# A change to a kernel

A Trainium2 kernel in Tile. Each change is traced through the code before it is run; then its result is given, and at the end why.

## The inputs

The reference program's inputs, by name, type and shape:

~~~text
L0_attn_x: float32 [4, 1024, 256]
L0_attn_w_qkv: float32 [768, 256]
L0_attn_w_proj: float32 [256, 256]
L0_attn_b_proj: float32 [256]
L0_attn_q_gamma: float32 [16]
L0_attn_q_beta: float32 [16]
L0_attn_k_gamma: float32 [16]
L0_attn_k_beta: float32 [16]
L0_ffn_w_gate: int32 [768, 256]
L0_ffn_w_up: int32 [768, 256]
L0_ffn_w_down: int32 [256, 768]
L1_attn_w_qkv: float32 [256, 768]
L1_attn_w_out: float32 [256, 256]
L1_attn_head_scales: float32 [8]
L1_ffn_norm_weight: float32 [256]
L1_ffn_router_weight: float32 [16, 256]
L1_ffn_router_bias: float32 [16]
L1_ffn_fc1_weight: float32 [12, 1024, 256]
L1_ffn_fc1_bias: float32 [12, 1024]
L1_ffn_fc2_weight: float32 [12, 256, 1024]
L1_ffn_fc2_bias: float32 [12, 256]
L1_ffn_constant_vectors: float32 [2, 256]
~~~

## The kernel

This version passes the check below. Parts that the changes do not touch are left out, as marked.

~~~python
from contextlib import ExitStack
import numpy as np
import concourse.bass as bass
import concourse.tile as tile
from concourse import mybir
from concourse._compat import with_exitstack
from concourse.masks import make_identity
F32 = mybir.dt.float32
BF16 = mybir.dt.bfloat16
I32 = mybir.dt.int32
AF = mybir.ActivationFunctionType
ALU = mybir.AluOpType
AX = mybir.AxisListType
PSUM = bass.MemoryType.PSUM
DRAM = bass.MemoryType.DRAM
P = 128
B, S, C = 4, 1024, 256
N = B * S
NT = N // P
TB = S // P
H0, D0, G0 = 16, 16, 4
H1, D1, G1 = 8, 32, 2
FF0 = 768
# ... lines 24 to 26 left out
NCOL = NSLOT // P
# ... lines 28 to 30 left out
def postln_layers_kernel(ctx: ExitStack, tc: tile.TileContext, a: dict, out: bass.AP):
    nc = tc.nc
    const = ctx.enter_context(tc.tile_pool(name="const", bufs=1))
    dram = ctx.enter_context(tc.tile_pool(name="dram", bufs=1, space=DRAM))
# ... lines 35 to 41 left out
    neg_half = const.tile([P, 1], F32, name="neg_half")
    nc.gpsimd.memset(neg_half, -0.5)
# ... lines 44 to 49 left out
    x_d = dram.tile([N, C], F32, name="x_d")
    xn_d = dram.tile([N, C], F32, name="xn_d")
    x_rows = x_d.rearrange("(p t) d -> p t d", t=NT)
    xn_rows = xn_d.rearrange("(p t) d -> p t d", t=NT)
    lg = const.tile([P, NT, E], F32, name="lg")
    def transpose_to(dst, src, pool, name):
        n = dst.shape[1]
        pt = pool.tile([P, 512], F32, tag="m", name=name)
        for i in range(n):
            nc.tensor.transpose(pt[:, i * P : (i + 1) * P], src(i), ident)
        nc.any.tensor_copy(dst, pt[:, : n * P].rearrange("p (n q) -> p n q", n=n))
    def inv_std(work, var, n, name):
        rs = work.tile([P, n], F32, tag="rstd", bufs=4, name=f"rs_{name}")
        nc.gpsimd.tensor_scalar(rs, var, 1e-5, None, ALU.add)
        nc.gpsimd.tensor_tensor(rs, rs, neg_half.to_broadcast([P, n]), ALU.pow)
        return rs
    def normalise(x, mean, rs):
        nc.vector.tensor_scalar(x, x, mean, rs, ALU.subtract, ALU.mult)
    with ExitStack() as main:
        ps_big = main.enter_context(tc.tile_pool(name="ps_big", bufs=3, space=PSUM))
        ps_av = main.enter_context(tc.tile_pool(name="ps_av", bufs=1, space=PSUM))
# ... lines 71 to 77 stand in the diff
            return ps_m.tile([P, 512], F32, tag="m", name=name)
        def load_xin(b, j, name):
            t = act.tile([P, 2, 256], F32, tag="xin", bufs=2, name=f"xin{name}_{b}_{j}")
            lo = b * S + j * 256
            nc.sync.dma_start(t, a["xT"][:, lo : lo + 256].rearrange("(c p) n -> p c n", p=P))
            return t
        w0 = wp.tile([P, 2, 3 * C], F32, name="w0")
        for c in range(2):
            nc.sync.dma_start(w0[:, c], a["w0qkv"][c * P : (c + 1) * P, :])
        cosT = act.tile([P, TB, D0], F32, tag="tmp", bufs=2, name="cosT")
        nc.scalar.dma_start(cosT, a["cos"].rearrange("(t p) d -> p t d", p=P))
        sinT = act.tile([P, TB, D0], F32, tag="tmp", bufs=2, name="sinT")
        nc.scalar.dma_start(sinT, a["sin"].rearrange("(t p) d -> p t d", p=P))
        gam = act.tile([P, 2, D0], F32, tag="avs", bufs=2, name="gam")
        nc.scalar.dma_start(gam.rearrange("p s d -> p (s d)"), a["gamma"].partition_broadcast(P))
        bet = act.tile([P, 2, D0], F32, tag="avs", bufs=2, name="bet")
        nc.scalar.dma_start(bet.rearrange("p s d -> p (s d)"), a["beta"].partition_broadcast(P))
        wsum0 = act.tile([P, 32], F32, tag="hT", bufs=1, name="wsum0")
        for c in range(2):
            w3 = w0[:, c, 0 : 2 * C].rearrange("p (h d) -> p h d", h=32)
            nc.vector.tensor_reduce(wsum0, w3, AX.X, ALU.add)
            nc.vector.tensor_scalar_mul(wsum0, wsum0, -1.0 / D0)
            nc.vector.tensor_tensor(w3, w3, wsum0.unsqueeze(2).to_broadcast([P, 32, D0]), ALU.add)
        half = D0 // 2
        swaps = ((slice(0, half), slice(half, D0)), (slice(half, D0), slice(0, half)))
        gc, gs, bt = [], [], []
        for s in range(2):
            k = float(D0) ** -0.5 if s == 0 else 1.0
            c_, s_, b_ = [wp.tile([P, TB, D0], F32, name=f"rope_{n}_{s}") for n in ("gc", "gs", "bt")]
            x_ = act.tile([P, TB, D0], F32, tag="tmpz", bufs=1, name=f"rope_x_{s}")
            for dst, vec, m in ((c_, gam, k * D0**0.5), (b_, bet, k)):
                nc.vector.tensor_tensor(dst, cosT, vec[:, s : s + 1, :].to_broadcast([P, TB, D0]), ALU.mult)
                nc.vector.tensor_scalar_mul(dst, dst, m)
            for dst, vec, m in ((s_, gam, k * D0**0.5), (x_, bet, k)):
                for to, of in swaps:
                    nc.vector.tensor_tensor(
                        dst[:, :, to], sinT[:, :, to], vec[:, s : s + 1, of].to_broadcast([P, TB, half]), ALU.mult
                    )
                nc.vector.tensor_scalar_mul(dst, dst, m)
            nc.vector.tensor_tensor(b_, b_, x_, ALU.add)
            gc.append(c_)
            gs.append(s_)
            bt.append(b_)
        tokq = []
        for i in range(2):
            tok = act.tile([P, TB, 4, 32], F32, name=f"tokq_{i}")
            nc.gpsimd.memset(tok, 0.0)
            tokq.append(tok)
        tokk = act.tile([P, TB, 4, 32], F32, name="tokk")
        nc.vector.memset(tokk, 0.0)
        nc.vector.memset(tokk[:, :, :, 16:17], 1.0)
        va0 = act.tile([P, TB, H0, 32], F32, name="va0")
# ... lines 130 to 133 left out
        def project_qk(b, pr, first=False):
            def piece(j, big):
                if j == 0:
                    heads[b, pr] = (
                        act.tile([P, TB, 2, 8, D0], F32, tag="xr", bufs=1, name=f"xr_{b}_{pr}"),
                        act.tile([P, TB, 2, 8], F32, tag="ss", bufs=1, name=f"ss_{b}_{pr}"),
                    )
                xr, ss = heads[b, pr]
                xin = load_xin(b, j, f"k{pr}")
                ps = bank(f"qk0_{b}_{pr}_{j}", big)
                for i in range(2):
                    for c in range(2):
                        nc.tensor.matmul(
                            ps[:, i * 256 : (i + 1) * 256],
                            xin[:, c, i * P : (i + 1) * P],
                            w0[:, c, pr * 256 : (pr + 1) * 256],
                            start=c == 0,
                            stop=c == 1,
# ... lines 152 to 174 stand in the diff
                xin = load_xin(b, j, "v")
                ps = bank(f"v0_{b}_{j}", big)
                for i in range(2):
                    for c in range(2):
                        nc.tensor.matmul(
                            ps[:, i * 256 : (i + 1) * 256],
                            xin[:, c, i * P : (i + 1) * P],
                            w0[:, c, 512:768],
                            start=c == 0,
                            stop=c == 1,
                        )
                nc.scalar.copy(va0[:, 2 * j : 2 * j + 2, :, 0:D0], ps.rearrange("p (t h d) -> p t h d", t=2, h=H0))
            return [lambda big, j=j: piece(j, big) for j in range(4)]
        class Maxima:
            def __init__(self, b, g, engines):
# ... lines 190 to 214 stand in the diff
                for i in range(4):
                    nc.tensor.transpose(
                        pt[:, i * P : (i + 1) * P], src[:, 4 * u + i].rearrange("p h d -> p (h d)"), ident
                    )
                nc.scalar.copy((self.kT if s else self.qT)[:, u * 512 : (u + 1) * 512], pt)
            def pair(self, i, hp):
                t, u = i // 2, i % 2
                sc = ps_big.tile([P, 2, 512], F32, tag="big", name=f"mx0_{self.b}_{self.g}_{t}_{u}_{hp}")
                for j in range(2):
                    r = slice(64 * hp + 32 * j, 64 * hp + 32 * j + 32)
# ... lines 225 to 227 left out
                        self.kT[r, u * 512 : (u + 1) * 512],
                        start=True,
                        stop=True,
                    )
# ... lines 232 to 243 stand in the diff
            def pair(self, i, hp):
                qb, kt = i // 8, i % 8
                sc = ps_big.tile([P, 2, 512], F32, tag="big", name=f"sc0_{self.b}_{self.g}_{i}_{hp}")
                for j in range(2):
                    r = slice(64 * hp + 32 * j, 64 * hp + 32 * j + 32)
# ... lines 249 to 260 left out
            def values(self, i):
# ... lines 262 to 264 left out
                for h in range(4):
                    nc.tensor.matmul(
# ... lines 267 to 270 left out
                        stop=kt == TB - 1,
                    )
                if kt == TB - 1:
                    self.avs[qb] = act.tile([P, 512], F32, tag="avs", bufs=2, name=f"avs0_{self.b}_{self.g}_{qb}")
                    nc.scalar.copy(self.avs[qb], self.av)
            def unload(self, qb, big=False):
                pt = bank(f"pto_{self.b}_{self.g}_{qb}", big)
                for t in range(4):
                    nc.tensor.transpose(pt[:, t * P : (t + 1) * P], self.avs[qb][:, t * P : (t + 1) * P], ident)
                p4 = pt.rearrange("p (t h d) -> p t h d", t=4, h=4)
                rc = act.tile([P, 4, 4], F32, tag="rc", bufs=2, name=f"rc_{self.b}_{self.g}_{qb}")
                nc.vector.reciprocal(rc, p4[:, :, :, D0])
                nc.vector.tensor_tensor(
                    self.oq[:, 4 * qb : 4 * qb + 4, 64 * self.g : 64 * self.g + 64].rearrange(
                        "p t (h d) -> p t h d", h=4
                    ),
                    p4[:, :, :, 0:D0],
                    rc.unsqueeze(3).to_broadcast([P, 4, 4, D0]),
                    ALU.mult,
                )
        xs = {}
        def load_x(b):
# ... lines 293 to 301 stand in the diff
            x, mv = xs[b, t], mvs[b]
            nc.vector.tensor_tensor(x, ps, x, ALU.add)
            st = act.tile([P, 6], F32, tag="bnst", bufs=4, name=f"st_{name}_{b}_{t}")
# ... lines 305 to 313 stand in the diff
                if c == 0:
                    oTs[h] = act.tile([P, 2, 512], F32, tag="hT", bufs=1, name=f"oT{name}_{b}_{h}")
                pt = bank(f"pt{name}_{b}_{h}_{c}", big)
                for i in range(4):
                    nc.tensor.transpose(
                        pt[:, i * P : (i + 1) * P], oqs[b][:, 4 * h + i, c * P : (c + 1) * P], ident
                    )
                nc.scalar.copy(oTs[h][:, c, :], pt)
            def project(j, big):
                ps = bank(f"pp{name}_{b}_{j}", big)
                for i in range(2):
                    q = slice((2 * j + i) % 4 * P, ((2 * j + i) % 4 + 1) * P)
# ... lines 326 to 330 left out
                    add_residual(b, 2 * j + i, ps[:, i * 256 : (i + 1) * 256], name)
            out = []
            for h in range(2):
                out += [lambda big, h=h, c=c: turn(h, c, big) for c in range(2)]
# ... lines 335 to 340 stand in the diff
                for i in range(2):
                    o = (2 * c + i) * P
                    nc.tensor.transpose(pt[:, o : o + P], xs[b, 2 * j + i][:, c * P : (c + 1) * P], ident)
            nc.scalar.copy(d.rearrange("p c n -> p (c n)"), pt)
            return d
        def ffn0(b):
            xT, hT = {}, {}
            def turn(j, big):
                xT[j] = turn_x(b, j, "f", big)
            def gate_up(j, f, big):
                if f == 0:
                    hT[j] = act.tile([P, FF0 // P, 256], F32, tag="hT", bufs=1, name=f"hT_{b}_{j}")
                ps = bank(f"gu_{b}_{j}_{f}", big)
                for i, w in enumerate((wg, wu)):
                    for c in range(2):
                        nc.tensor.matmul(
                            ps[:, i * 256 : (i + 1) * 256],
                            w[:, c, f * P : (f + 1) * P],
                            xT[j][:, c, :],
                            start=c == 0,
                            stop=c == 1,
                        )
                sg = act.tile([P, 256], F32, tag="sg", bufs=1, name=f"sg_{b}_{j}_{f}")
                nc.scalar.activation(sg, ps[:, 0:256], AF.Tanh, scale=0.5)
                nc.vector.scalar_tensor_tensor(sg, sg, 1.0, ps[:, 0:256], ALU.add, ALU.mult)
                nc.vector.tensor_tensor(hT[j][:, f, :], ps[:, 256:512], sg, ALU.mult)
            def down(j, i, big):
                dn = bank(f"dn_{b}_{j}_{i}", big)
                for f in range(FF0 // P):
                    nc.tensor.matmul(
                        dn[:, :C],
                        hT[j][:, f, i * P : (i + 1) * P],
                        wd[:, f, :],
                        start=f == 0,
                        stop=f == FF0 // P - 1,
                    )
                add_residual(b, 2 * j + i, dn[:, :C], "f")
            out = [lambda big: turn(0, big)]
            for j in range(4):
                out += [lambda big, j=j, f=f: gate_up(j, f, big) for f in range(FF0 // P)]
                if j < 3:
                    out.append(lambda big, j=j: turn(j + 1, big))
# ... lines 383 to 389 stand in the diff
                for i in range(2):
                    st = act.tile([P, 6], F32, tag="bnst", bufs=4, name=f"st_r_{b}_{j}_{i}")
                    nc.vector.bn_stats(st, xs[b, 2 * j + i])
# ... lines 393 to 418 stand in the diff
                        )
                nc.vector.tensor_tensor(
                    lg[:, t0 : t0 + 2, :],
                    pl[:, : 2 * E].rearrange("p (t e) -> p t e", t=2),
# ... lines 423 to 429 stand in the diff
            def turn(j, big):
                if j == 0:
                    for g in range(G1):
                        qTs[b, g] = act.tile([P, S], F32, tag="q1", bufs=G1, name=f"qT1_{b}_{g}")
                        kTs[b, g] = act.tile([P, S], F32, tag="k1", bufs=G1, name=f"kT1_{b}_{g}")
                    va1[b] = act.tile([P, TB, C], F32, tag="va1", bufs=1, name=f"va1_{b}")
                xT[j] = turn_x(b, j, "a", big)
            def piece(j, s, big):
                ps = bank(f"p1_{b}_{j}_{s}", big)
                for i in range(2):
                    for c in range(2):
                        if s == 2:
                            lhs, rhs = xT[j][:, c, i * P : (i + 1) * P], w1v[:, c, :]
                        else:
                            lhs, rhs = (w1qf, w1k)[s][:, c, i * P : (i + 1) * P], xT[j][:, c, :]
                        nc.tensor.matmul(ps[:, i * 256 : (i + 1) * 256], lhs, rhs, start=c == 0, stop=c == 1)
                if s == 2:
                    nc.scalar.copy(va1[b][:, 2 * j : 2 * j + 2, :].rearrange("p t c -> p (t c)"), ps)
                else:
                    for g in range(G1):
                        to = (qTs, kTs)[s][b, g][:, j * 256 : (j + 1) * 256]
                        nc.scalar.copy(to, ps[:, g * 256 : (g + 1) * 256])
            out = []
            for j in range(4):
                out.append(lambda big, j=j: turn(j, big))
                out += [lambda big, j=j, s=s: piece(j, s, big) for s in range(3)]
            return out
        mx_units = [(t, u) for t in range(TB) for u in range(1 + t // 4)]
        sc_units = [(qb, kt) for qb in range(2) for kt in range(4 * qb + 4)]
        class Maxima1:
            def __init__(self, b, g):
                self.b, self.g = b, g
                self.part = act.tile([P, TB, 2, 4], F32, tag="part", bufs=3, name=f"part1_{b}_{g}")
                self.nmT = act.tile([P, S], BF16, tag="nmT", bufs=2, name=f"nmT_{b}_{g}")
            def unit(self, i):
# ... lines 465 to 469 left out
                    ps_big.tile([P, 2, 512], F32, tag="big", name=f"mx1_{self.b}_{self.g}_{t}_{u}_{hp}")
                    for hp in range(2)
                ]
                for h in range(4):
                    r = slice(32 * h, 32 * h + 32)
# ... lines 475 to 484 left out
                for hp in range(2):
                    nc.vector.tensor_reduce(
                        self.part[:, t, u, 2 * hp : 2 * hp + 2], scs[hp][:, :, :n], AX.X, ALU.max, negate=True
                    )
            def split(self, u):
                ts = slice(4 * u, 4 * u + 4)
                m = self.part[:, ts, 0, :]
# ... lines 492 to 497 left out
            def turn(self, u):
                pt = ps_big.tile([P, 2 * S], BF16, tag="big", name=f"ptm_{self.b}_{self.g}_{u}")
                for i in range(4):
                    nc.tensor.transpose(
                        pt[:, i * P : (i + 1) * P], nm3[:, i].rearrange("p h d -> p (h d)"), ident_h
                    )
                nc.vector.tensor_copy(self.nmT[:, u * 512 : (u + 1) * 512], pt[:, :512])
        class Attend1:
            def __init__(self, m, oq):
                self.m, self.oq, self.b, self.g, self.pes, self.avs = m, oq, m.b, m.g, {}, {}
            def scores(self, i):
# ... lines 509 to 511 left out
                    ps_big.tile([P, 2, 512], F32, tag="big", name=f"sc1_{self.b}_{self.g}_{i}_{hp}")
# ... lines 513 to 527 left out
                for hp in range(2):
# ... lines 529 to 541 left out
                    pes.append(pe)
# ... lines 543 to 566 left out
            def unload(self, qb):
                pt = ps_big.tile([P, 2, 512], F32, tag="big", name=f"pto1_{self.b}_{self.g}_{qb}")
                for k in range(2):
                    for t in range(4):
                        q = slice(t * P, (t + 1) * P)
                        nc.tensor.transpose(pt[:, k, q], self.avs[qb, k][:, q], ident)
                p5 = pt.rearrange("p k (t h d) -> p k t h d", t=4, h=4)
                rc = act.tile([P, 4, 4], F32, tag="rc", bufs=2, name=f"rc1_{self.b}_{self.g}_{qb}")
                nc.vector.reciprocal(rc, p5[:, 1, :, :, 0])
                nc.vector.tensor_tensor(
                    self.oq[:, 4 * qb : 4 * qb + 4, P * self.g : P * self.g + P].rearrange(
                        "p t (h d) -> p t h d", h=4
                    ),
                    p5[:, 0],
                    rc.unsqueeze(3).to_broadcast([P, 4, 4, D1]),
                    ALU.mult,
                )
        groups = {}
        oq0, oq1, ends = {}, {}, {}
        both_pool = (nc.gpsimd, nc.gpsimd)
        def first_units(b):
            oq0[b] = act.tile([P, TB, C], F32, tag="oq", bufs=2, name=f"oq0_{b}")
            last = None
            for g in range(G0):
                n = 4 * b + g
                at = Attend(groups[n], oq0[b])
                mx = groups.get(n + 1)
                for i in range(16):
                    for hp in range(2):
                        exp = at.pair(i, hp)
                        red = mx.pair(i, 1 - hp) if mx is not None else None
                        exp()
                        if red is not None:
                            red()
                        if hp == 0:
                            if i > 0:
# ... lines 603 to 622 stand in the diff
            def end(big):
                last.unload(1, big)
            ends[b] = end
        def second_units(b):
            oq1[b] = act.tile([P, TB, C], F32, tag="oq", bufs=2, name=f"oq1_{b}")
            now = Maxima1(b, 0)
            for i in range(12):
# ... lines 630 to 632 left out
                if i == 5:
                    now.turn(0)
                if i == 11:
                    now.split(1)
                yield
            last = None
            for g in range(G1):
                nxt = Maxima1(b, g + 1) if g + 1 < G1 else None
                at = Attend1(now, oq1[b])
                for i in range(12):
                    at.scores(i)
                    if i > 0:
                        at.values(i - 1)
                    elif last is not None:
                        last.values(11)
                    if i == 1:
                        now.turn(1)
                        if last is not None:
                            last.unload(1)
                    if nxt is not None:
# ... lines 653 to 655 left out
                        if i == 5:
                            nxt.turn(0)
                        if i == 11:
                            nxt.split(1)
                    if i == 6:
                        at.unload(0)
                    yield
                last, now = at, nxt
            last.values(11)
            last.unload(1)
        def weave(units, n, pieces, big, mid=(), at=0):
# ... lines 667 to 672 stand in the diff
                    continue
                left = len(pieces)
                while left and (done < total * (u + 1) // n):
                    pieces.pop(0)(big)
# ... lines 677 to 687 stand in the diff
        b0p = wp.tile([P, C], F32, name="b0p")
        nc.scalar.dma_start(b0p, a["b0p"].partition_broadcast(P))
        w0p = wp.tile([P, 2, C], F32, name="w0p")
# ... lines 691 to 703 stand in the diff
        w1k = wp.tile([P, 2, C], F32, name="w1k")
        nc.scalar.dma_start(w1k, a["w1k"].rearrange("(c p) f -> p c f", p=P))
        w1v = wp.tile([P, 2, C], F32, name="w1v")
        nc.scalar.dma_start(w1v, a["w1v"].rearrange("(c p) f -> p c f", p=P))
        w1o = wp.tile([P, 2, C], F32, name="w1o")
        nc.scalar.dma_start(w1o, a["w1o"].rearrange("(c p) f -> p c f", p=P))
        dirs = wp.tile([P, H1, 3], F32, name="dirs")
        nc.scalar.dma_start(dirs.rearrange("p h d -> p (h d)"), a["dirs"].partition_broadcast(P))
# ... lines 712 to 721 stand in the diff
            nc.vector.tensor_scalar_mul(w1q[:, c], w1q[:, c], float(D1) ** -0.5)
            nc.vector.tensor_tensor(w1q[:, c, :, 0:3], w1q[:, c, :, 0:3], wdir, ALU.add)
        wr = wp.tile([P, 2, E], F32, name="wr")
        nc.scalar.dma_start(wr, a["wr"].rearrange("(c p) e -> p c e", p=P))
        rb = wp.tile([P, E], F32, name="rb")
# ... lines 727 to 757 stand in the diff
                second_units(b - 1), 36, first_end(b) + project_qk(b + 1, 1) + project_v(b + 1) + ffn[:cut], True
            )
            weave(
                first_units(b + 1),
                64,
# ... lines 763 to 774 stand in the diff
    mw = ctx.enter_context(tc.tile_pool(name="mw", bufs=1))
    mo = ctx.enter_context(tc.tile_pool(name="mo", bufs=1))
    def load_expert(e):
        f1 = mw.tile([P, 2, FF1], F32, tag="f1", bufs=2, name=f"f1_{e}")
        nc.sync.dma_start(f1, a["fc1"][e].rearrange("(c p) f -> p c f", p=P))
        f2 = mw.tile([P, FF1 // P, C], F32, tag="f2", bufs=2, name=f"f2_{e}")
        nc.scalar.dma_start(f2, a["fc2"][e].rearrange("(c p) f -> p c f", p=P))
        return f1, f2
    cv = mw.tile([P, 2, C], F32, name="cv")
# ... lines 784 to 786 left out
    b2 = mw.tile([P, EM, C], F32, name="b2")
    nc.sync.dma_start(b2.rearrange("p e c -> p (e c)"), a["b2"].partition_broadcast(P))
    loaded = [load_expert(0)]
    before = mw.tile([P, P], F32, name="before")
# ... lines 791 to 796 left out
    eidx_i = mw.tile([P, E], I32, name="eidx_i")
# ... lines 798 to 800 left out
    tok_i = mw.tile([P, NT], I32, name="tok_i")
    nc.gpsimd.iota(tok_i, pattern=[[1, NT]], base=0, channel_multiplier=NT)
    trash_i = mw.tile([P, 1], I32, name="trash_i")
# ... lines 804 to 809 left out
    zeros = mw.tile([P, C], F32, name="zeros")
    nc.gpsimd.memset(zeros, 0.0)
    zeros_i = mw.tile([P, NCOL + 1], I32, name="zeros_i")
    nc.gpsimd.memset(zeros_i, 0)
    tabs = []
    for j in range(NTAB):
        tb = dram.tile([NSLOT + P, 1], I32, name=f"tab_{j}")
        nc.sync.dma_start(tb.rearrange("(p f) o -> p (f o)", p=P), zeros_i)
        tabs.append(tb)
    eo_d = dram.tile([NSLOT + P, C], F32, name="eo_d")
    nc.sync.dma_start(eo_d[NSLOT : NSLOT + P, :], zeros)
    xall = mo.tile([P, NT, C], F32, name="xall")
    xn = mo.tile([P, NT, C], F32, name="xn")
    for t in range(0, NT, 8):
        nc.sync.dma_start(xn[:, t : t + 8, :], xn_rows[:, t : t + 8, :])
        nc.sync.dma_start(xall[:, t : t + 8, :], x_rows[:, t : t + 8, :])
    xs = [xall[:, t] for t in range(NT)]
    def over_e(v):
        return v.unsqueeze(2).to_broadcast([P, NT, E])
    eidx_b = eidx.unsqueeze(1).to_broadcast([P, NT, E])
    red = mo.tile([P, NT], F32, name="red")
    nc.vector.tensor_reduce(red, lg, AX.X, ALU.max)
    nc.vector.tensor_tensor(lg, lg, over_e(red), ALU.subtract)
    nc.scalar.activation(lg, lg, AF.Exp)
    nc.vector.tensor_reduce(red, lg, AX.X, ALU.add)
    nc.vector.reciprocal(red, red)
    nc.vector.tensor_tensor(lg, lg, over_e(red), ALU.mult)
# ... lines 837 to 874 left out
    wk, slots = [], []
# ... lines 876 to 913 left out
    src = mo.tile([P, NCOL], I32, name="src")
    with nc.allow_low_precision(reason="sums of one row number and zeros, below 2^24"):
        nc.vector.tensor_reduce(src, tabv.rearrange("p j c -> p c j"), AX.X, ALU.add)
    gs = mo.tile([P, NT], F32, name="gs")
# ... lines 918 to 938 left out
    for e in range(EM):
# ... lines 940 to 952 left out
        hT = mo.tile([P, FF1 // P, CAP], F32, tag="hTm", bufs=2, name=f"hTm_{e}")
        for f in range(0, FF1 // P, 2):
            ph = ps_big.tile([P, S], F32, tag="big", name=f"ph_{e}_{f}")
# ... lines 956 to 982 left out
    GRP = 8
    for t0 in range(0, NT, GRP):
        mv = mo.tile([P, GRP, 2], F32, tag="mvo", bufs=2, name=f"mvo_{t0}")
        for t in range(t0, t0 + GRP):
# ... lines 987 to 996 left out
            st = mo.tile([P, 6], F32, tag="bnst", bufs=4, name=f"st_o_{t}")
            nc.vector.bn_stats(st, xs[t])
            nc.vector.bn_aggr(mv[:, t - t0], st)
        rs = inv_std(mo, mv[:, :, 1], GRP, f"o_{t0}")
# ... lines 1001 to 1003 left out
def _arrays(i):
# ... lines 1005 to 1010 left out
    dirs = np.array([[(h >> 2 & 1) * 2 - 1, (h >> 1 & 1) * 2 - 1, (h & 1) * 2 - 1] for h in range(H1)], f)
    dirs = (dirs / np.sqrt(f(3.0))).astype(f)
# ... lines 1013 to 1058 left out
~~~

## The check

Each version is built for the chip and then run in the instruction-level simulator with its race detector on. The run must end, and the outputs must be finite and agree with the reference within bounds. A version can fail by a data race, a semaphore race, a deadlock, NaN or inf, wrong values, a read of memory that it has not written, or a refusal by the build. The simulator fills memory that was never written with NaN and refuses most reads of bytes that still belong to an earlier tile. Tile gives a tile its slot at its first write; tiles of one tag take their slots in the order in which the code first writes them, while other ready work may be reordered; a deadlock over slots is found when the kernel is built.

## Change 1, to the kernel above

~~~diff
--- before.py
+++ after.py
@@ -71,7 +71,20 @@
         ps_m = main.enter_context(tc.tile_pool(name="ps_m", bufs=1, space=PSUM))
         wp = main.enter_context(tc.tile_pool(name="wp", bufs=1))
         act = main.enter_context(tc.tile_pool(name="act", bufs=1))
-        main.enter_context(tc.manual_schedule(engines={mybir.EngineType.PE}))
+        main.enter_context(tc.manual_schedule())
+        due = []
+        now_at = [0]
+        def later(n, fn):
+            due.append((now_at[0] + n, fn))
+        def tick():
+            now_at[0] += 1
+            run = [f for at, f in due if at <= now_at[0]]
+            due[:] = [d for d in due if d[0] > now_at[0]]
+            for f in run:
+                f()
+        def flush():
+            while due:
+                tick()
         def bank(name, big):
             if big:
                 return ps_big.tile([P, 2, 512], F32, tag="big", name=name)[:, 0, :]
@@ -152,23 +165,32 @@
                         )
                 x = xr[:, 2 * j : 2 * j + 2].rearrange("p t s h d -> p (t s h d)")
                 nc.scalar.copy(x, ps)
-                sq = act.tile([P, 512], F32, tag="sq", bufs=1, name=f"sq0_{b}_{pr}_{j}")
-                nc.gpsimd.tensor_tensor(sq, x, x, ALU.mult)
-                nc.vector.tensor_reduce(
-                    ss[:, 2 * j : 2 * j + 2].rearrange("p t s h -> p (t s h)"),
-                    sq.rearrange("p (h d) -> p h d", d=D0),
-                    AX.X,
-                    ALU.add,
-                )
-                if j == 3:
-                    flat = ss.rearrange("p t s h -> p (t s h)")
-                    if first:
+                part = ss[:, 2 * j : 2 * j + 2].rearrange("p t s h -> p (t s h)")
+                def squares():
+                    sq = act.tile([P, 512], F32, tag="sq", bufs=1, name=f"sq0_{b}_{pr}_{j}")
+                    nc.gpsimd.tensor_tensor(sq, x, x, ALU.mult)
+                    def sums():
+                        nc.vector.tensor_reduce(part, sq.rearrange("p (h d) -> p h d", d=D0), AX.X, ALU.add)
+                    return sums
+                def roots(k):
+                    p = part[:, 16 * k : 16 * k + 16]
+                    if k == 0:
+                        nc.gpsimd.tensor_scalar(part, part, D0 * 1e-6, None, ALU.add)
+                    nc.gpsimd.tensor_tensor(p, p, neg_half.to_broadcast([P, 16]), ALU.pow)
+                if first:
+                    squares()()
+                    if j == 3:
+                        flat = ss.rearrange("p t s h -> p (t s h)")
                         nc.vector.tensor_scalar_add(flat, flat, D0 * 1e-6)
                         nc.scalar.activation(flat, flat, AF.Sqrt)
                         nc.vector.reciprocal(flat, flat)
-                    else:
-                        nc.gpsimd.tensor_scalar(flat, flat, D0 * 1e-6, None, ALU.add)
-                        nc.gpsimd.tensor_tensor(flat, flat, neg_half.to_broadcast([P, TB * 16]), ALU.pow)
+                else:
+                    def start():
+                        sums = squares()
+                        later(1, sums)
+                    later(1, start)
+                    for k in range(2):
+                        later(3 + k, lambda k=k: roots(k))
             return [lambda big, j=j: piece(j, big) for j in range(4)]
         def project_v(b):
             def piece(j, big):
@@ -190,25 +212,39 @@
                 self.b, self.g, self.tok = b, g, tokq[g % 2]
                 xr, ss = heads[b, g // 2]
                 hs = slice(4 * (g % 2), 4 * (g % 2) + 4)
-                engines[0].memset(self.tok[:, :, :, 16:17], 0.0)
-                for s, u in ((0, 0), (0, 1), (1, 0), (1, 1)):
+                def over_heads(v, ts):
+                    return v[:, ts, :].unsqueeze(2).to_broadcast([P, 4, 4, v.shape[-1]])
+                def rotate(s, u):
                     eng, to_tok = engines[s], (self.tok, tokk)[s]
                     ts = slice(4 * u, 4 * u + 4)
                     x = xr[:, ts, s, hs, :]
                     y = act.tile([P, 4, 4, D0], F32, tag="tmp", bufs=2, name=f"y0_{b}_{g}_{s}_{u}")
                     z = act.tile([P, 4, 4, D0], F32, tag="tmpz", bufs=1, name=f"z0_{b}_{g}_{s}_{u}")
-                    def over_heads(v):
-                        return v[:, ts, :].unsqueeze(2).to_broadcast([P, 4, 4, v.shape[-1]])
+                    if (s, u) == (0, 0):
+                        eng.memset(self.tok[:, :, :, 16:17], 0.0)
                     for to, of in swaps:
-                        eng.tensor_tensor(z[:, :, :, to], x[:, :, :, of], over_heads(gs[s][:, :, to]), ALU.mult)
-                    eng.tensor_tensor(y, x, over_heads(gc[s]), ALU.mult)
+                        eng.tensor_tensor(z[:, :, :, to], x[:, :, :, of], over_heads(gs[s][:, :, to], ts), ALU.mult)
+                        yield
+                    eng.tensor_tensor(y, x, over_heads(gc[s], ts), ALU.mult)
+                    yield
                     eng.tensor_tensor(y, y, z, ALU.add)
-                    r = ss[:, ts, s, hs].unsqueeze(3).to_broadcast([P, 4, 4, D0])
-                    eng.tensor_tensor(y, y, r, ALU.mult)
-                    eng.tensor_tensor(to_tok[:, ts, :, 0:D0], y, over_heads(bt[s]), ALU.add)
+                    yield
+                    eng.tensor_tensor(y, y, ss[:, ts, s, hs].unsqueeze(3).to_broadcast([P, 4, 4, D0]), ALU.mult)
+                    yield
+                    eng.tensor_tensor(to_tok[:, ts, :, 0:D0], y, over_heads(bt[s], ts), ALU.add)
+                    yield
+                def steps():
+                    for s, u in ((0, 0), (1, 0), (0, 1), (1, 1)):
+                        yield from rotate(s, u)
+                self.left = steps()
                 self.part = act.tile([P, TB, 2, 4], F32, tag="part", bufs=3, name=f"part0_{b}_{g}")
                 self.qT = act.tile([P, S], F32, tag="qT", bufs=3, name=f"qT0_{b}_{g}")
                 self.kT = act.tile([P, S], F32, tag="kT", bufs=3, name=f"kT0_{b}_{g}")
+            def rotate(self, n=None):
+                while n is None or n > 0:
+                    if next(self.left, self) is self:
+                        return
+                    n = n if n is None else n - 1
             def turn(self, s, u, big=False, name=""):
                 pt = bank(f"pt{s}_{self.b}_{self.g}_{u}{name}", big)
                 src = tokk if s else self.tok
@@ -232,12 +268,11 @@
                 return lambda: nc.vector.tensor_reduce(
                     self.part[:, t, u, 2 * hp : 2 * hp + 2], sc, AX.X, ALU.max, negate=True
                 )
-            def close(self, u, big=False):
+            def close(self, u):
                 ts = slice(4 * u, 4 * u + 4)
                 nc.vector.tensor_tensor(
                     self.tok[:, ts, :, 16], self.part[:, ts, 0, :], self.part[:, ts, 1, :], ALU.min
                 )
-                self.turn(0, u, big, "a")
         class Attend:
             def __init__(self, m, oq):
                 self.m, self.oq, self.b, self.g, self.pes, self.avs = m, oq, m.b, m.g, {}, {}
@@ -293,9 +328,9 @@
             for t in range(TB):
                 x = act.tile([P, C], F32, tag="x", bufs=2 * TB, name=f"x_{b}_{t}")
                 nc.sync.dma_start(x, a["x"][(b * TB + t) * P : (b * TB + t + 1) * P, :])
-                nc.gpsimd.tensor_tensor(x, x, b0p, ALU.add)
                 xs[b, t] = x
-        mvs = {}
+                later(4 + t, lambda x=x: nc.gpsimd.tensor_tensor(x, x, b0p, ALU.add))
+        mvs, open_rows = {}, set()
         def add_residual(b, t, ps, name):
             if t % 2 == 0:
                 mvs[b] = act.tile([P, 2, 2], F32, tag="mv", bufs=4, name=f"mv_{name}_{b}_{t}")
@@ -305,9 +340,16 @@
             nc.vector.bn_stats(st, x)
             nc.vector.bn_aggr(mv[:, t % 2], st)
             if t % 2:
-                rs = inv_std(act, mv[:, :, 1], 2, f"{name}_{b}_{t}")
-                for i in range(2):
-                    normalise(xs[b, t - 1 + i], mv[:, i, 0:1], rs[:, i : i + 1])
+                key = (b, t // 2)
+                def root():
+                    rs = inv_std(act, mv[:, :, 1], 2, f"{name}_{b}_{t}")
+                    def rows():
+                        for i in range(2):
+                            normalise(xs[b, t - 1 + i], mv[:, i, 0:1], rs[:, i : i + 1])
+                        open_rows.discard(key)
+                    later(1, rows)
+                open_rows.add(key)
+                later(1, root)
         def out_project(b, oqs, w, name):
             oTs = {}
             def turn(h, c, big):
@@ -335,6 +377,7 @@
                 out += [lambda big, j=j: project(j, big) for j in (2 * h, 2 * h + 1)]
             return out
         def turn_x(b, j, name, big):
+            assert (b, j) not in open_rows
             d = act.tile([P, 2, 256], F32, tag="xT", bufs=2, name=f"xT{name}_{b}_{j}")
             pt = bank(f"ptx{name}_{b}_{j}", big)
             for c in range(2):
@@ -383,7 +426,9 @@
                 out += [lambda big, j=j, i=i: down(j, i, big) for i in range(2)]
             return out
         def route(b):
-            def piece(j, big):
+            xns, xnT = {}, {}
+            def stats(j, big):
+                assert (b, j) not in open_rows
                 t0 = b * TB + 2 * j
                 ms = act.tile([P, 2], F32, tag="ms", bufs=2, name=f"ms_{b}_{j}")
                 mv = act.tile([P, 2, 2], F32, tag="mv", bufs=4, name=f"mvr_{b}_{j}")
@@ -393,26 +438,35 @@
                     nc.vector.bn_aggr(mv[:, i], st)
                 nc.vector.tensor_tensor(ms, mv[:, :, 0], mv[:, :, 0], ALU.mult)
                 nc.vector.tensor_tensor(ms, ms, mv[:, :, 1], ALU.add)
-                rr = inv_std(act, ms, 2, f"rms_{b}_{j}")
-                xn = act.tile([P, 2, C], F32, tag="xn", bufs=1, name=f"xn_{b}_{j}")
-                for i in range(2):
-                    x = xs[b, 2 * j + i]
-                    nc.vector.scalar_tensor_tensor(xn[:, i], x, rr[:, i : i + 1], nw, ALU.mult, ALU.mult)
-                    nc.sync.dma_start(x_rows[:, t0 + i, :], x)
-                nc.sync.dma_start(xn_rows[:, t0 : t0 + 2, :], xn)
-                d = act.tile([P, 2, 256], F32, tag="xT", bufs=2, name=f"xnT_{b}_{j}")
+                def root():
+                    rr = inv_std(act, ms, 2, f"rms_{b}_{j}")
+                    def rows():
+                        xn = act.tile([P, 2, C], F32, tag="xn", bufs=1, name=f"xn_{b}_{j}")
+                        xns[j] = xn
+                        for i in range(2):
+                            x = xs[b, 2 * j + i]
+                            nc.vector.scalar_tensor_tensor(xn[:, i], x, rr[:, i : i + 1], nw, ALU.mult, ALU.mult)
+                            nc.sync.dma_start(x_rows[:, t0 + i, :], x)
+                        nc.sync.dma_start(xn_rows[:, t0 : t0 + 2, :], xn)
+                    later(1, rows)
+                later(1, root)
+            def turn(j, big):
+                xn = xns[j]
+                xnT[j] = d = act.tile([P, 2, 256], F32, tag="xT", bufs=2, name=f"xnT_{b}_{j}")
                 pt = bank(f"ptn_{b}_{j}", big)
                 for c in range(2):
                     for i in range(2):
                         o = (2 * c + i) * P
                         nc.tensor.transpose(pt[:, o : o + P], xn[:, i, c * P : (c + 1) * P], ident)
                 nc.scalar.copy(d.rearrange("p c n -> p (c n)"), pt)
+            def logits(j, big):
+                t0 = b * TB + 2 * j
                 pl = bank(f"pl_{b}_{j}", big)
                 for i in range(2):
                     for c in range(2):
                         nc.tensor.matmul(
                             pl[:, i * E : (i + 1) * E],
-                            d[:, c, i * P : (i + 1) * P],
+                            xnT[j][:, c, i * P : (i + 1) * P],
                             wr[:, c, :],
                             start=c == 0,
                             stop=c == 1,
@@ -423,7 +477,15 @@
                     rb.unsqueeze(1).to_broadcast([P, 2, E]),
                     ALU.add,
                 )
-            return [lambda big, j=j: piece(j, big) for j in range(4)]
+            st, tu, lo = [
+                [lambda big, j=j, f=f: f(j, big) for j in range(4)] for f in (stats, turn, logits)
+            ]
+            out = [st[0], wait, wait, tu[0]]
+            for j in range(1, 4):
+                out += [st[j], lo[j - 1], wait, tu[j]]
+            return out + [lo[3]]
+        def wait(big):
+            pass
         qTs, kTs, va1 = {}, {}, {}
         def project1(b):
             xT = {}
@@ -603,20 +665,25 @@
                                 at.values(i - 1)
                             elif last is not None:
                                 last.values(15)
-                    if i == 2:
+                            if i == 3:
+                                groups[n].turn(0, 1, name="a")
+                            if i == 5 and last is not None:
+                                last.unload(1)
+                            if i == 10 and mx is not None:
+                                mx.turn(0, 0, name="a")
+                            if i == 11:
+                                at.unload(0)
+                            if i >= 12 and n + 2 in groups:
+                                groups[n + 2].turn((i - 12) // 2, i % 2)
+                    if i == 0:
                         groups[n].close(1)
-                    if i == 3 and last is not None:
-                        last.unload(1)
-                    if i == (8 if g == 2 else 2):
-                        if n + 2 < G0 * B:
-                            nb, ng = divmod(n + 2, G0)
-                            groups[n + 2] = Maxima(nb, ng, both_pool)
-                    if i == 9 and mx is not None:
+                    if i == 3 and n + 2 < G0 * B:
+                        nb, ng = divmod(n + 2, G0)
+                        groups[n + 2] = Maxima(nb, ng, both_pool)
+                    if i >= 4 and n + 2 in groups:
+                        groups[n + 2].rotate(4)
+                    if i == 8 and mx is not None:
                         mx.close(0)
-                    if i == 10:
-                        at.unload(0)
-                    if i >= 12 and n + 2 in groups:
-                        groups[n + 2].turn((i - 12) // 2, i % 2)
                     yield
                 last = at
             last.values(15)
@@ -667,6 +734,7 @@
             mid = list(mid)
             done, total = 0, len(pieces) + len(mid)
             for u, _ in enumerate(units):
+                tick()
                 if u >= at and mid:
                     mid.pop(0)(big)
                     done += 1
@@ -677,11 +745,14 @@
                     done, left = done + 1, left - 1
             for piece in pieces:
                 piece(big)
+                tick()
         def straight(pieces):
             for k, piece in enumerate(pieces):
                 piece(k % 3 != 0)
+                tick()
         straight(project_qk(0, 0, first=True))
         groups[0] = Maxima(0, 0, (nc.gpsimd, nc.vector))
+        groups[0].rotate()
         for k in range(4):
             groups[0].turn(k // 2, k % 2, big=k % 2 == 0)
         groups[1] = Maxima(0, 1, both_pool)
@@ -691,13 +762,17 @@
         nc.scalar.dma_start(w0p, a["w0p"].rearrange("(c p) f -> p c f", p=P))
         def dequant(src, name, n, scale):
             w = wp.tile([P, n, 2 * FF0 // n], F32, name=name)
-            for u in range(2):
-                cs = slice(u * n // 2, (u + 1) * n // 2)
-                wi = act.tile([P, n // 2, 2 * FF0 // n], I32, tag="pe", bufs=4, name=f"{name}_i{u}")
-                nc.scalar.dma_start(wi, a[src].rearrange("(c p) f -> p c f", p=P)[:, cs, :])
-                nc.gpsimd.tensor_copy(w[:, cs, :], wi)
-            nc.vector.tensor_scalar_mul(w, w, scale)
-            return w
+            parts = []
+            def load():
+                wi = act.tile([P, n, 2 * FF0 // n], I32, tag="hT", bufs=1, name=f"{name}_i")
+                nc.sync.dma_start(wi, a[src].rearrange("(c p) f -> p c f", p=P))
+                parts.append(wi.rearrange("p c f -> p (c f)"))
+            def convert(k):
+                cs = slice(k * FF0 // 2, (k + 1) * FF0 // 2)
+                wf = w.rearrange("p c f -> p (c f)")[:, cs]
+                nc.gpsimd.tensor_copy(wf, parts[0][:, cs])
+                later(1, lambda: nc.vector.tensor_scalar_mul(wf, wf, scale))
+            return w, [load, None] + [lambda k=k: convert(k) for k in range(4)]
         w1q = wp.tile([P, 2, H1, D1], F32, name="w1q")
         nc.scalar.dma_start(w1q.rearrange("p c h d -> p c (h d)"), a["w1q"].rearrange("(c p) f -> p c f", p=P))
         w1qf = w1q.rearrange("p c h d -> p c (h d)")
@@ -712,10 +787,11 @@
         hsc = wp.tile([P, H1], F32, name="hsc")
         nc.scalar.dma_start(hsc, a["hs"].partition_broadcast(P))
         dhs = wp.tile([P, H1, 3], F32, name="dhs")
-        nc.vector.tensor_tensor(dhs, dirs, hsc.unsqueeze(2).to_broadcast([P, H1, 3]), ALU.mult)
         wdir = wp.tile([P, H1, 3], F32, name="wdir")
         wsum = wp.tile([P, H1], F32, name="wsum")
-        for c in range(2):
+        def geometric(c):
+            if c == 0:
+                nc.vector.tensor_tensor(dhs, dirs, hsc.unsqueeze(2).to_broadcast([P, H1, 3]), ALU.mult)
             nc.vector.tensor_tensor(wdir, w1q[:, c, :, 0:3], dirs, ALU.mult)
             nc.vector.tensor_reduce(wsum, wdir, AX.X, ALU.add)
             nc.vector.tensor_tensor(wdir, dhs, wsum.unsqueeze(2).to_broadcast([P, H1, 3]), ALU.mult)
@@ -727,31 +803,38 @@
         nc.scalar.dma_start(rb, a["rb"].partition_broadcast(P))
         nw = wp.tile([P, C], F32, name="nw")
         nc.scalar.dma_start(nw, a["nw"].partition_broadcast(P))
-        load_x(0)
-        early = project_v(0) + project_qk(0, 1, first=True)
+        early = project_v(0) + project_qk(0, 1)
         for i in range(16):
             for red in [groups[0].pair(i, hp) for hp in range(2)]:
                 red()
+            tick()
+            groups[1].rotate(4)
             if i == 8:
                 groups[0].close(0)
-            if 3 <= i < 7:
-                groups[1].turn((i - 3) // 2, (i - 3) % 2)
-            if 7 <= i < 15 and i != 8:
+            if i == 10:
+                groups[0].turn(0, 0, name="a")
+            elif 12 <= i:
+                groups[1].turn((i - 12) // 2, i % 2)
+            elif early:
                 early.pop(0)(False)
-        for piece in early:
-            piece(False)
-        wg = dequant("wg", "wg", 2, 1.0 / 127.0)
-        wu = dequant("wu", "wu", 2, 0.5 / 127.0)
-        wd = dequant("wd", "wd", 6, 1.0 / 127.0)
+        assert not early
+        prep = [lambda: load_x(0), None, lambda: geometric(0), lambda: geometric(1)]
+        wg, steps = dequant("wg", "wg", 2, 1.0 / 127.0)
+        prep += steps
+        wu, steps = dequant("wu", "wu", 2, 0.5 / 127.0)
+        prep += steps
+        wd, steps = dequant("wd", "wd", 6, 1.0 / 127.0)
+        prep += steps
+        prep = [(lambda big, f=f: f()) if f else wait for f in prep]
         def first_end(b):
             return [lambda big: ends[b](big)] + out_project(b, oq0, w0p, "a0")
         def second_end(b):
             return out_project(b, oq1, w1o, "a1") + route(b)
         cut = 19
-        weave(first_units(0), 64, [], False, project_qk(1, 0), 26)
+        weave(first_units(0), 64, prep, False, project_qk(1, 0), 30)
         straight(project_qk(1, 1) + project_v(1))
         load_x(1)
-        weave(first_units(1), 64, first_end(0) + ffn0(0) + project1(0), False, project_qk(2, 0), 26)
+        weave(first_units(1), 64, first_end(0) + ffn0(0) + project1(0), False, project_qk(2, 0), 30)
         for b in (1, 2):
             ffn = ffn0(b)
             weave(
@@ -763,12 +846,13 @@
                 second_end(b - 1) + [lambda big, b=b: load_x(b + 1)] + ffn[cut:] + project1(b),
                 False,
                 project_qk(b + 2, 0) if b + 2 < B else (),
-                26,
+                30,
             )
         weave(second_units(2), 36, first_end(3) + ffn0(3), True)
         straight(project1(3))
         weave(second_units(3), 36, second_end(2), True)
         straight(second_end(3))
+        flush()
     ps_big = ctx.enter_context(tc.tile_pool(name="ps_ph", bufs=2, space=PSUM))
     ps_av = ctx.enter_context(tc.tile_pool(name="ps_py", bufs=2, space=PSUM))
     ps_m = ctx.enter_context(tc.tile_pool(name="ps_pt", bufs=2, space=PSUM))
~~~

### Trace

1. Hunks in diff order.
   - `manual_schedule(engines={PE})` becomes `manual_schedule()`. A tick queue is added: `later`, `tick`, `flush`.
   - `project_qk`: the square, sum and root steps go to later ticks unless `first`. Tags `xr`, `ss` (bufs=1) and `sq` (bufs=1).
   - `Maxima`: rotation becomes a generator, advanced by `rotate(n)`. Tags `tmp` (2), `tmpz` (1); buffers `tokq`, `tokk`.
   - `close` no longer calls `turn`.
   - `load_x`, `add_residual` and `route` defer their Pool and Vector steps. `open_rows` asserts are added, and `xns`, `xnT` are carried between pieces.
   - `first_units`: the places of `close`, `turn`, `unload` and `rotate` move.
   - `weave` and `straight` tick.
   - `dequant`: one I32 tile in tag `hT`, converted in quarters. `geometric(c)` replaces a loop.
   - The prologue loop over 16 units interleaves `groups[1].rotate(4)` with `early`. `mid` starts at 30 instead of 26. `flush()` is added at the end.

2. Scheduling. The old argument restricted manual order to PE. Without it, no engine set is named, so the written order is taken to bind Pool, ACT and DVE as well as PE. The whole tick scheme, which places Pool and Vector work by hand, fits that reading. What an engine does then follows the code order, so written order decides every slot question below.

3. `later` and `tick`. `now_at[0] += 1`, then entries with `at <= now_at[0]` run. `due` is trimmed before they run, so entries appended by a running function survive. `later(1, sums)` called within tick T runs at T+1. This closes: `due[:] = [...]` precedes `for f in run`.

4. `project_qk` closures. `j`, `x`, `part` belong to each call of `piece`, so late calls see the right values. `part` is 2*2*8 = 32 wide and `roots(k)` takes 16k..16k+15 for k=0,1. Epsilon is added to all 32 at k=0 only. A piece at tick T squares at T+1, sums at T+2, and takes roots at T+3 and T+4. Values close.

5. Rotation step count. `rotate(s, u)` yields twice in the swap loop, then four more times, so 6 steps. The order is (0,0), (1,0), (0,1), (1,1), giving steps 0-5, 6-11, 12-17, 18-23. `x = xr[:, ts, s, hs, :]` is read in steps 18 and 19 (swaps) and again in step 20, `eng.tensor_tensor(y, x, over_heads(gc[s], ts), ALU.mult)`. `rotate(4)` advances four, so six calls are needed.

6. Prologue, by hand. `straight(project_qk(0, 0, first=True))` writes `xr_0_0`. `groups[0].rotate()` with no argument runs its 24 steps. `groups[1] = Maxima(0, 1, both_pool)` binds `heads[0, 0]`, hence `xr_0_0`, and all its steps are on Pool. None has run before the loop. Each trip: pairs, `tick()`, `groups[1].rotate(4)`, then perhaps `early.pop(0)(False)`. `early` is four `project_v(0)` pieces followed by four `project_qk(0, 1)` pieces.
   - i=0: steps 0-3, v piece 0.
   - i=3: steps 12-15, v piece 3.
   - i=4: steps 16-19, then `project_qk(0, 1)` piece 0.
   - i=5: tick, steps 20-23, then piece 1.
   - i=7: piece 3, so `assert not early` holds.

7. Question: does `xr_0_1` get its slot while `xr_0_0` is still needed? At i=4 piece 0 makes `xr_0_1` with `tag="xr", bufs=1`, and its first write is `nc.scalar.copy(x, ps)` on ACT. Step 20, which reads `xr_0_0`, is written only at i=5. A tile's release depends on all its accessors, so the ACT copy must wait for step 20 on Pool. A later reader alone is not yet fatal: ACT could stand still while Pool moves on to step 20.

8. What does Pool meet before step 20? Piece 0 at i=4 also did `later(1, start)`, since `early` is now `project_qk(0, 1)` without `first=True`. The i=5 trip calls `tick()` before `groups[1].rotate(4)`. So `start` runs first and `squares()` writes `nc.gpsimd.tensor_tensor(sq, x, x, ALU.mult)` on Pool, where `x` is a view of `xr_0_1`. This multiply reads the ACT copy's result. Pool's order is therefore: steps 16-19, the square, steps 20-23.

9. The cycle: the square on Pool waits for the ACT copy into `xr_0_1`. The ACT copy waits for the single `xr` slot, still held by `xr_0_0`. `xr_0_0` is released only after step 20. Step 20 stands behind the square on Pool, and the Trainium skill's PSUM page says the GpSimdE queue is strict FIFO. Nothing else can free the slot, because the tag has one buffer. The scheduler can give neither instruction a place while keeping Pool's written order. With free reordering on Pool, step 20 could pass the square, but `manual_schedule()` no longer leaves Pool out.

10. Does the steady state repeat it? In `first_units`, group n+2 rotates at i=4..9. For n=1 (units 20 to 25) it reads `xr_0_1`, and `mid` starts `project_qk(1, 0)` at unit 30, after the last step. Group 4 starts rotating at unit 36. Its first `ss` read, step 4, falls at unit 37, and the roots of pieces 0 and 1 (units 30, 31) are emitted by tick 35. Step 16 at unit 40 needs pieces 2 and 3, whose last root is at 37. The steady state closes; only the prologue crosses.

11. Token buffers. Group n+2 shares `tokq[g % 2]` with group n. `groups[n].turn(0, 1, name="a")` is emitted at i=3, before `rotate(4)` from i=4 writes there. `tokk` of group n+1 was turned at i=14 and 15 of the previous group. `mx.close(0)` at i=8 follows the pairs for t=0..3, which end at i=7. These close. `qT` and `kT` hold three groups in three slots, and n+3 first writes at i=12 of the next group, after attention n has ended.

12. `dequant`. The I32 tile is 1536 * 4 = 6144 bytes, the same as `hT_` ([6, 256] F32). The `load` of `wu` comes after the four converts of `wg`, in order. Quarters of 384 cover 1536 elements. Closes.

13. `route` and `open_rows`. `st[0], wait, wait, tu[0]` leaves two ticks for `root` and `rows`, and later turns keep `lo` and `wait` between. About 63 pieces over 64 units, or 25 over 36, give no more than one piece per tick. The last `project` of `out_project` is well over two ticks from the next read of its own rows. No assert failure is seen.

14. Ranking: the certain and earliest fault is the cycle of steps 7 to 9, in the prologue at i=4 and i=5, over the single `xr` slot. It depends on no timing, only on written order. Since slots are resolved at build time, the forecast is that the build reports a deadlock. The remaining doubt is whether default manual order really binds Pool.

Verdict before the run: it deadlocks (chance of passing: 6 in 100).

### Result

The version deadlocked.

~~~text
DeadlockException: Deadlock detected!
Tile xr_0_1_395 (needed by I-404, InstTensorCopy from kernel.py::167) is waiting for a slot of tag 'xr' of pool 'act' (bufs=1); all of that tag's slots are held by xr_0_0_157.
Tile xink1_0_3_459 (needed by I-460, InstDMACopy from kernel.py::95) is waiting for a slot of tag 'xin' of pool 'act' (bufs=2); all of that tag's slots are held by xink1_0_1_419, xink1_0_2_438.
Tile qk0_0_1_1_421 (needed by I-422, InstMatmult from kernel.py::159) is waiting for a slot of tag 'm' of pool 'ps_m' (bufs=1); all of that tag's slots are held by qk0_0_1_0_399.
If the tiles on a line above must be live at the same time, raise bufs= for their tag or give some of them another tag.
  line 1139, in kernel: with tile.TileContext(nc) as tc:
~~~

## Trying a fix

Steps 7 to 9 found this fault. The message's first line is its slot wait: `xr_0_1_395`, needed by I-404, against `xr_0_0_157` in the one buffer of `xr`. The `xin` and `m` lines are the queue behind that copy. All 24 rotation steps must precede piece 0.

~~~diff
--- before.py
+++ after.py
@@ -809,5 +809,5 @@
                 red()
             tick()
-            groups[1].rotate(4)
+            groups[1].rotate(6)
             if i == 8:
                 groups[0].close(0)
~~~

Four trips of six steps use up all 24 steps at i=0 to 3, so the last reads of `xr_0_0` and `ss_0_0` are written before `project_qk(0, 1)` first writes their successors at i=4. No tile is added, and `tokk` was already turned for group 0. The steady state keeps four steps per unit, and its `xr` uses do not cross. The doubt left is a second fault later in the weaves or in left-out lines. Chance of passing: 83 in 100.

The patched version passed the check.

The run confirms that finishing the rotation before the `early` pieces of `project_qk(0, 1)` ends the deadlock; the patched version was not run on a chip. It cures the cycle and keeps the tick scheme. "All 24 rotation steps must precede piece 0" overstates the need: step 20 ahead of the square would break the cycle (not run). The successor of `ss_0_0` is first written at i=6, by `sums`, not at i=4. Given up is the prologue's four-step pacing: no rotation step now stands among the `project_qk(0, 1)` pieces.

## Why change 1 failed

The rule: where an engine keeps written order, the last reader of a single-slot tile on that engine must be written ahead of any instruction there that needs the next tile. That `manual_schedule()` binds Pool is an inference that both runs fit. Before the change, manual order named only PE, and the `Maxima` constructor wrote the whole rotation before the loop, ahead of `early`.

On a chip. The build stops while the instructions are being ordered, so no program exists and nothing reaches a chip.

The trace in hindsight. The forecast was right. Steps 5 to 9 decided it and hold. Step 2's reading of `manual_schedule()` was an inference; the result fits it, which supports it against the doubt left in step 14. Step 13 has a gap: `first_end(3) + ffn0(3)` is 45 pieces over 36 units, and the `first_units(1)` weave has 65 over 64 with `mid`, so one piece per tick does not hold there. The patched version passed with those weaves unchanged.

To carry over. When deferred work is woven by hand into an engine kept in written order, check for each single-buffer tag that the old tile's last reader on that engine is written before any instruction there that needs the new tile.
